# Online-softmax attention pooling folded into the second layer norm loop, with gate normalisation deferred past top-2 selection

A Trainium2 kernel in raw Bass, reviewed for correctness before it was run.

## The reference

~~~python
import numpy as np
import jax
import jax.numpy as jnp
def _softmax(x, axis=-1):
    return jax.nn.softmax(x, axis=axis)
def _gelu(x):
    return jax.nn.gelu(x, approximate=True)
def _silu(x):
    return jax.nn.silu(x)
def _sigmoid(x):
    return jax.nn.sigmoid(x)
def _layernorm(x, axis=-1, eps=1e-05):
    m = jnp.mean(x, axis=axis, keepdims=True)
    v = jnp.var(x, axis=axis, keepdims=True)
    return (x - m) / jnp.sqrt(v + eps)
def _scatter_add(tgt, idx, src, axis=0):
    return tgt.at[idx].add(src)
def _segment_sum(src, seg, n):
    return jax.ops.segment_sum(src, seg, n)
kernel_name = 'mk_gps_d1_gnn_r8_112815'
def setup_inputs(seed: int=0):
    np.random.seed(seed)
    _w = jnp.asarray
    def _rec_inputs():
        import jax
        import jax.numpy as jnp
        _gk = jax.random.key(seed)
        x = -0.0002117 + 1 * jax.random.normal(jax.random.fold_in(_gk, 1), (1250, 512), jnp.float32)
        _s = jax.random.randint(jax.random.fold_in(_gk, 2), (10000,), 0, 1250, jnp.int32)
        _d = jax.random.randint(jax.random.fold_in(_gk, 3), (10000,), 0, 1250, jnp.int32)
        _loop = jnp.arange(1250, dtype=jnp.int32)
        src = jnp.concatenate([_s, _d, _loop])
        dst = jnp.concatenate([_d, _s, _loop])
        _o = jnp.argsort(dst, stable=True)
        src = src[_o]
        dst = dst[_o]
        edge_weight = jax.random.uniform(jax.random.fold_in(_gk, 12), (21250,), jnp.float32, 0.0, 0.999999)
        return (x, src, dst, edge_weight)
    x, src, dst, edge_weight = _rec_inputs()
    def _L0_gnn_setup():
        import jax, jax.numpy as jnp
        import numpy as np
        N_NODES = 6250
        N_EDGES = 200000
        IN_F = 512
        OUT_F = 512
        key = jax.random.key(seed)
        k1, k2, k3, k4, k5 = jax.random.split(key, 5)
        input = jax.random.normal(k1, (N_NODES, IN_F), dtype=jnp.float32)
        edge_index = jax.random.randint(k2, (2, N_EDGES), 0, N_NODES, dtype=jnp.int64)
        edge_vals = jax.random.uniform(k3, (N_EDGES,), dtype=jnp.float32)
        stdv = 1.0 / np.sqrt(OUT_F)
        weight = jax.random.uniform(k4, (IN_F, OUT_F), dtype=jnp.float32, minval=-stdv, maxval=stdv)
        bias = jax.random.uniform(k5, (OUT_F,), dtype=jnp.float32, minval=-stdv, maxval=stdv)
        return {'input': input, 'edge_index': edge_index, 'edge_vals': edge_vals, 'weight': weight, 'bias': bias}
    _L0_gnn_all = _L0_gnn_setup()
    _L0_gnn_in = {k: v for k, v in _L0_gnn_all.items() if k in ('weight', 'bias')}
    del _L0_gnn_all
    def _L0_mix_setup():
        import jax, jax.numpy as jnp
        import numpy as np
        DIM = 512
        HEADS = 8
        DIM_HEAD = 64
        SLICE = 32
        INNER = HEADS * DIM_HEAD
        key = jax.random.key(seed)
        ks = jax.random.split(key, 8)
        B, N = (8, 1024)
        s = 0.02
        return {'x': jax.random.normal(ks[0], (B, N, DIM), dtype=jnp.float32), 'W_in': jax.random.normal(ks[1], (DIM, INNER), dtype=jnp.float32) * s, 'b_in': jnp.zeros((INNER,), dtype=jnp.float32), 'Wq': jax.random.normal(ks[2], (DIM_HEAD, SLICE), dtype=jnp.float32) * s, 'Wk': jax.random.normal(ks[3], (DIM_HEAD, SLICE), dtype=jnp.float32) * s, 'Wv': jax.random.normal(ks[4], (DIM_HEAD, DIM_HEAD), dtype=jnp.float32) * s, 'W_out': jax.random.normal(ks[5], (INNER, DIM), dtype=jnp.float32) * s, 'b_out': jnp.zeros((DIM,), dtype=jnp.float32)}
    _L0_mix_all = _L0_mix_setup()
    _L0_mix_in = {k: v for k, v in _L0_mix_all.items() if k in ('W_in', 'b_in', 'Wq', 'Wk', 'Wv', 'W_out', 'b_out')}
    del _L0_mix_all
    def _L0_ffn_setup():
        import jax, jax.numpy as jnp
        import numpy as np
        B, S, D = (32, 512, 512)
        E, H, O, K = (8, 256, 512, 2)
        key = jax.random.key(seed)
        ks = jax.random.split(key, 5)
        sc = lambda k, shape, scale: jax.random.normal(k, shape, jnp.float32) * scale
        return {'x': sc(ks[0], (B, S, D), 1.0), 'attn_w': sc(ks[1], (D, 1), 0.05), 'attn_b': jnp.zeros((1,), jnp.float32), 'gate_w': sc(ks[2], (D, E), 0.05), 'gate_b': jnp.zeros((E,), jnp.float32), 'w1': sc(ks[3], (E, D, H), 0.02), 'b1': jnp.zeros((E, H), jnp.float32), 'w2': sc(ks[4], (E, H, O), 0.02), 'b2': jnp.zeros((E, O), jnp.float32)}
    _L0_ffn_all = _L0_ffn_setup()
    _L0_ffn_in = {k: v for k, v in _L0_ffn_all.items() if k in ('attn_w', 'attn_b', 'gate_w', 'gate_b', 'w1', 'b1', 'w2', 'b2')}
    del _L0_ffn_all
    return {'x': x, 'src': src, 'dst': dst, 'edge_weight': edge_weight, 'L0_gnn_weight': _L0_gnn_in['weight'], 'L0_gnn_bias': _L0_gnn_in['bias'], 'L0_mix_W_in': _L0_mix_in['W_in'], 'L0_mix_b_in': _L0_mix_in['b_in'], 'L0_mix_Wq': _L0_mix_in['Wq'], 'L0_mix_Wk': _L0_mix_in['Wk'], 'L0_mix_Wv': _L0_mix_in['Wv'], 'L0_mix_W_out': _L0_mix_in['W_out'], 'L0_mix_b_out': _L0_mix_in['b_out'], 'L0_ffn_attn_w': _L0_ffn_in['attn_w'], 'L0_ffn_attn_b': _L0_ffn_in['attn_b'], 'L0_ffn_gate_w': _L0_ffn_in['gate_w'], 'L0_ffn_gate_b': _L0_ffn_in['gate_b'], 'L0_ffn_w1': _L0_ffn_in['w1'], 'L0_ffn_b1': _L0_ffn_in['b1'], 'L0_ffn_w2': _L0_ffn_in['w2'], 'L0_ffn_b2': _L0_ffn_in['b2']}
def reference(x, src, dst, edge_weight, L0_gnn_weight, L0_gnn_bias, L0_mix_W_in, L0_mix_b_in, L0_mix_Wq, L0_mix_Wk, L0_mix_Wv, L0_mix_W_out, L0_mix_b_out, L0_ffn_attn_w, L0_ffn_attn_b, L0_ffn_gate_w, L0_ffn_gate_b, L0_ffn_w1, L0_ffn_b1, L0_ffn_w2, L0_ffn_b2):
    import jax
    import jax.numpy as jnp
    def _L0_gnn_ref(input, edge_index, edge_vals, weight, bias):
        import jax, jax.numpy as jnp
        import numpy as np
        N_NODES = 6250
        N_EDGES = 200000
        IN_F = 512
        OUT_F = 512
        support = jnp.matmul(input, weight)
        dst, src = (edge_index[0], edge_index[1])
        messages = support[src] * edge_vals[:, None]
        output = jax.ops.segment_sum(messages, dst, num_segments=input.shape[0])
        return output + bias
    def _L0_mix_ref(x, W_in, b_in, Wq, Wk, Wv, W_out, b_out):
        import jax, jax.numpy as jnp
        import numpy as np
        DIM = 512
        HEADS = 8
        DIM_HEAD = 64
        SLICE = 32
        INNER = HEADS * DIM_HEAD
        B, N, C = x.shape
        x_mid = (x @ W_in + b_in).reshape(B, N, HEADS, DIM_HEAD).transpose(0, 2, 1, 3)
        q = x_mid @ Wq
        k = x_mid @ Wk
        v = x_mid @ Wv
        q = jax.nn.softmax(q, axis=-1)
        k = jax.nn.softmax(k, axis=-2)
        kv = jnp.einsum('bhns,bhnc->bhsc', k, v)
        qkv = jnp.einsum('bhns,bhsc->bhnc', q, kv)
        qkv = qkv.transpose(0, 2, 1, 3).reshape(B, N, INNER)
        return qkv @ W_out + b_out
    def _L0_ffn_ref(x, attn_w, attn_b, gate_w, gate_b, w1, b1, w2, b2):
        import jax, jax.numpy as jnp
        import numpy as np
        B, S, D = (32, 512, 512)
        E, H, O, K = (8, 256, 512, 2)
        scores = x @ attn_w + attn_b
        aw = jax.nn.softmax(scores, axis=1)
        pooled = jnp.sum(x * aw, axis=1)
        gates = jax.nn.softmax(pooled @ gate_w + gate_b, axis=-1)
        _, idx = jax.lax.top_k(gates, K)
        mask = jnp.sum(jax.nn.one_hot(idx, E, dtype=gates.dtype), axis=-2)
        g = gates * mask
        g = g / (jnp.sum(g, axis=-1, keepdims=True) + 1e-09)
        h = jax.nn.gelu(jnp.einsum('bsd,edh->ebsh', x, w1) + b1[:, None, None, :], approximate=False)
        eo = jax.nn.gelu(jnp.einsum('ebsh,eho->ebso', h, w2) + b2[:, None, None, :], approximate=False)
        return jnp.einsum('ebso,be->bso', eo, g)
    edge_index = jnp.stack([src, dst])
    xn = _layernorm(x, axis=-1)
    x = x + _L0_gnn_ref(xn, edge_index, edge_weight, L0_gnn_weight, L0_gnn_bias) + _L0_mix_ref(xn[None], L0_mix_W_in, L0_mix_b_in, L0_mix_Wq, L0_mix_Wk, L0_mix_Wv, L0_mix_W_out, L0_mix_b_out)[0]
    x = x + _L0_ffn_ref(_layernorm(x, axis=-1)[None], L0_ffn_attn_w, L0_ffn_attn_b, L0_ffn_gate_w, L0_ffn_gate_b, L0_ffn_w1, L0_ffn_b1, L0_ffn_w2, L0_ffn_b2)[0]
    return x
_drawn_inputs = setup_inputs
def setup_inputs(seed=0):
    import zlib
    import numpy as np
    out = dict(_drawn_inputs(seed))
    spreads = {'L0_mix_b_in': (0.0, 0.344),
     'L0_mix_b_out': (0.0, 0.1),
     'L0_ffn_gate_b': (0.0, 0.8),
     'L0_ffn_b1': (0.0, 0.8),
     'L0_ffn_b2': (0.0, 0.372)}
    factors = {'L0_gnn_bias': 3.875,
     'L0_mix_W_in': 8.0,
     'L0_mix_Wq': 8.0,
     'L0_mix_Wk': 8.0,
     'L0_mix_Wv': 3.404,
     'L0_mix_W_out': 3.378,
     'L0_ffn_w1': 3.306,
     'L0_ffn_w2': 3.092}
    for name, (base, spread) in spreads.items():
        noise = np.random.default_rng([zlib.crc32(name.encode()), seed]).standard_normal(out[name].shape)
        drawn = base * np.exp(spread * noise) if base else spread * noise
        out[name] = jnp.asarray(drawn.astype(out[name].dtype))
    for name, factor in factors.items():
        out[name] = (out[name] * factor).astype(out[name].dtype)
    return out
~~~

## The kernel before

This version passed the check below.

Parts that the change does not touch are left out, as marked.

~~~python
from contextlib import ExitStack
import numpy as np
import concourse.bass as bass
from concourse import mybir
ALU = mybir.AluOpType
ACT = mybir.ActivationFunctionType
AX = mybir.AxisListType
F32, F16, BF16 = mybir.dt.float32, mybir.dt.float16, mybir.dt.bfloat16
I32, U32 = mybir.dt.int32, mybir.dt.uint32
P = 128
EPS = 1e-5
FAR = -1e30
def build(nc, x, src, dst, edge_weight, gnn_w, gnn_b, w_in, b_in, wq, wk, wv, w_out, b_out,
          attn_w, attn_b, gate_w, gate_b, w1, b1, w2, b2, out):
    N, D = x.shape
    NE = src.shape[0]
    HD, SL = wq.shape
    NH = D // HD
    NX, _, H = w1.shape
    T = (N + P - 1) // P
    NP = T * P
    TAIL = N - (T - 1) * P
    C = D // P
    HC = H // P
    RB = 16
    SEG = P // RB
    SPAN = NP // SEG
    BY_SPAN = (1 << 21) // SPAN + 1
    NB = NP // RB
    WIN = 3
    WE = WIN * P
    NT = NB * WIN
    GB = 512 // SPAN
    NG = (NB + GB - 1) // GB
    EP = 125
    EC = NE // EP
    LOW = 8
    BH = NB // LOW
# ... lines 39 to 41 left out
    Q = 4
    RING = 3
    SLOTS = [2, 1, 1] * T + [3, 3, 4, 4, 3, 3]
    assert sum(SLOTS) * Q == NT
    adj = nc.dram_tensor("adjacency", (NP, NP), F32).ap()
    adj_blocks = adj.rearrange("(b r) (h l) -> b (r h) l", r=RB, h=SEG)
    ctx = ExitStack()
    with ctx:
        def sb(name, shape, dt=F32):
            return ctx.enter_context(nc.sbuf_tensor(name, shape, dt))
        def sem(name):
            return ctx.enter_context(nc.semaphore(name))
        bank = [ctx.enter_context(nc.psum_tensor(f"bank{i}", [P, 512], F32)) for i in range(8)]
# ... lines 55 to 108 left out
        mid_t = sb("mid_t", [P, C, P])
        def carve(space, at, rows, dims, dt=F32):
            n = int(np.prod(dims))
            words = n if dt in (F32, I32) else (n + 1) // 2
# ... lines 113 to 120 left out
        AT = adj_space[:].rearrange("p (t n) -> p t n", t=T)
# ... lines 122 to 129 left out
        src_w, at = carve(adj_space, at, NB, [WE], I32)
        t_i, at = carve(adj_space, at, NB, [4, WE], I32)
        key_w, at = carve(adj_space, at, NB, [WE])
        assert at <= T * NP
        x2_space = sb("x2_space", [P, C * NP])
        x2_t = x2_space[:].rearrange("p (c n) -> p c n", c=C)
        k_sb, at = carve(x2_space, 0, P, [T, D // 2])
        b_out_b = x2_space[:, at:at + D]
        kxn, at = carve(x2_space, at, P, [2, D])
        kxn_t, at = carve(x2_space, at, P, [C, 2, P])
        place_w, at = carve(x2_space, at, NB, [WE])
        assert at <= C * NP
        hot_space = sb("hot_space", [P, (RING * (3 * P + SPAN) + 2 * P) * Q // 2])
        hot_row, at = carve(hot_space, 0, P, [RING, 3, P, Q], BF16)
        hot_col, at = carve(hot_space, at, P, [RING, SPAN, Q], BF16)
        hot_key, at = carve(hot_space, at, P, [2, P, Q], BF16)
        wgt_r = stage[:].rearrange("p a b n -> p (a b n)")[:, 0:NT]
        junk, at = carve(hot_space, 0, P, [D])
        x_t_space = sb("x_t_space", [P, 2 * C * P])
        x_t, _ = carve(x_t_space, 0, P, [2, C, P])
        k_diag, at = carve(x_t_space, 0, P, [2, P])
        k_max, at = carve(x_t_space, at, P, [D // 2])
        z_sb, _ = carve(x_t_space, 0, P, [2, D])
        s = {}
        def S(name):
            if name not in s:
                s[name] = sem(name)
            return s[name]
        XT, SUP, QK, QT = [[(k, t) for t in range(T)] for k in ("x_t", "support", "qk", "q_t")]
        uses = [
            ["count", "edges"] + [("adj", g) for g in range(0, NG, 2)]
            + [("expert", i) for i in range(0, 2 * T, 4)],
            ["start", "weights"] + ["covered"] + [("adj", g) for g in range(1, NG, 2)]
            + [("expert", i) for i in range(1, 2 * T, 4)],
            ["two_vt", ("w_in_t", 0), ("w_in_t", 2), "b_qk_row"] + XT + ["k_max_t"]
            + [("x2_t", m) for m in range(0, T, 2)] + ["score_max"] + [("expert", i) for i in range(2, 2 * T, 4)],
            [("w_in_t", 1), ("w_in_t", 3), "b_qk"] + QT + ["k_max_b"]
# ... lines 167 to 178 left out
        drained = [sem(f"drained{b}") for b in range(8)]
        def pt(use):
            return bank[turn[use][0]]
        def wait_free(eng, use):
            b, n = turn[use]
            if n:
                eng.wait_ge(drained[b], n)
        def wait_filled(eng, use):
            b, n = turn[use]
            eng.wait_ge(filled[b], n + 1)
        def wait_drained(eng, use):
            b, n = turn[use]
            eng.wait_ge(drained[b], n + 1)
        def groups_ended(before, after):
            ends = [min((g + 1) * GB, NB) * WIN for g in range(NG)]
            return [g for g in range(NG) if before < ends[g] <= after]
        def slot_tiles(k):
            return Q * sum(SLOTS[:k]), Q * sum(SLOTS[:k + 1])
        g_idx = [sb(f"g_idx{i}", [1, 8], U32) for i in range(1)][0]
        scores = sb("scores", [P, T])
        aw_b = sb("aw_b", [P, D])
        ab_b = sb("ab_b", [P, 1])
        tiny = sb("tiny", [P, 64])
        gw_sb = sb("gw_sb", [P, C, NX])
        gb_row = sb("gb_row", [1, NX])
        pooled = sb("pooled", [P, C])
        gate_b2 = sb("gate_b2", [P, 2])
        hid = AT[:, 0:4, :]
        e_w1 = AT[:, 4:6, 0:C * H].rearrange("p e (c h) -> p e c h", c=C)
        e_w2 = AT[:, 6:8, 0:HC * D].rearrange("p e (c n) -> p e c n", c=HC)
        e_b2 = AT[:, 8, 0:2 * D].rearrange("p (e n) -> p e n", e=2)
        e_b1 = tiny[:, 32:32 + 2 * HC].rearrange("p (e c) -> p e c", e=2)
        pre = support[:, 0:4, :]
        post = support[:, 4:8, :]
        rep_iota = stage[:, 0, 0, 0:P]
        rep_row = stage[:, 0, 1, 0:P]
        rep_col = stage[:, 0, 2, :]
        rep_acc = stage[:, 1, 0, :]
        rep_key, at = carve(hot_space, 0, EP, [EC])
        rep_place, at = carve(hot_space, at, EP, [EC])
        block = ctx.enter_context(nc.Block())
        @block.sync
        def _(sp):
            as_list = lambda a: a.rearrange("(p c) -> p c", p=EP)
            sp.dma_start(dst_all[:], as_list(dst)).then_inc(S("dst_in"), 16)
            sp.wait_ge(S("x_pad"), 1)
# ... lines 225 to 235 left out
            sp.dma_start(aw_b[:], attn_w.rearrange("d o -> (d o)").partition_broadcast(P)).then_inc(S("gate_in"), 16)
            sp.dma_start(ab_b[:], attn_b.partition_broadcast(P)).then_inc(S("gate_in"), 16)
            sp.dma_start(gw_sb[:], gate_w.rearrange("(c p) e -> p c e", p=P)).then_inc(S("gate_in"), 16)
            sp.dma_start(gb_row[:], gate_b.rearrange("(o e) -> o e", o=1)).then_inc(S("gate_in"), 16)
            for g in range(NG):
                nb = min(GB, NB - g * GB)
# ... lines 242 to 256 left out
            for k in range(T):
                sp.dma_start(AT[:, k, :], adj[P * k:P * (k + 1), :]).then_inc(S(f"adj_in{k}"), 16)
            sp.wait_ge(S("chosen"), 1)
            wait_filled(sp, ("out", T - 1))
            for e in range(2):
# ... lines 262 to 275 left out
        @block.gpsimd
        def _(pool):
            pool.memset(x_sb[:, T - 1, :], 0.0).then_inc(S("x_pad"), 1)
            pool.iota(iota_i[:], [[1, SPAN]], base=0, channel_multiplier=0).then_inc(S("iota_i"), 1)
            pool.iota(part_i[:], [[0, 1]], base=0, channel_multiplier=1).then_inc(S("iota_i"), 1)
            pool.memset(two_qk[:], 0.0).then_inc(S("two_zero"), 1)
            pool.memset(two_v[:], 0.0).then_inc(S("two_zero"), 1)
            pool.memset(ident[:], 0.0).then_inc(S("const0"), 1)
            pool.memset(is_high[:], 0.0).then_inc(S("const0"), 1)
            pool.memset(above_high[:], 1.0).then_inc(S("const0"), 1)
            pool.memset(tail_far[:], 0.0).then_inc(S("const0"), 1)
            pool.wait_ge(S("const0"), 4)
            pool.affine_select(out=ident[:], in_=ident[:], compare_op=ALU.not_equal, fill=1.0, base=0,
                               pattern=[[-1, P]], channel_multiplier=1).then_inc(S("ident"), 1)
            pool.affine_select(out=is_high[:], in_=is_high[:], compare_op=ALU.not_equal, fill=1.0, base=0,
                               pattern=[[1, BH], [0, LOW]], channel_multiplier=-1).then_inc(S("digits"), 1)
            pool.affine_select(out=above_high[:], in_=above_high[:], compare_op=ALU.is_gt, fill=0.0, base=0,
                               pattern=[[1, BH], [0, LOW]], channel_multiplier=-1).then_inc(S("digits"), 1)
            pool.affine_select(out=tail_far[:], in_=tail_far[:], compare_op=ALU.is_ge, fill=FAR, base=TAIL - 1,
                               pattern=[[0, 1]], channel_multiplier=-1).then_inc(S("const"), 1)
            pool.memset(ones[:], 1.0).then_inc(S("const"), 1)
            pool.memset(mid_t[:], 0.0).then_inc(S("const"), 1)
            pool.wait_ge(S("starts"), 1)
# ... lines 299 to 302 left out
            pool.wait_ge(S("b_sum_in"), 32)
            pool.tensor_tensor(b_sum[:], b_sum[:], b_out_b, ALU.add).then_inc(S("b_sum"), 1)
            pool.wait_ge(S("b_sum"), 1)
            pool.wait_ge(S("normed"), T)
            for t in range(T):
                pool.tensor_tensor(x_sb[:, t, :], x_sb[:, t, :], b_sum[:], ALU.add).then_inc(S("x_biased"), 1)
        @block.tensor
        def _(pe):
            mm = nc.tensor.matmul
            def end(ins, use):
                ins.then_inc(filled[turn[use][0]], 1)
            pe.wait_ge(S("list_hot"), 2)
# ... lines 315 to 448 left out
            with pe.If(missing != 0):
                with pe.Fori(0, NB * EC) as n:
                    pe.wait_ge(S("rep_hot"), n + 1)
                    mm(bank[0][:, 0:SPAN], rep_row[:], rep_col[:], start=True, stop=True).then_inc(S("rep_done"), 1)
            with pe.Else():
                pe.nop()
# ... lines 455 to 478 left out
            for h in range(2):
# ... lines 480 to 483 left out
                end(last, ("z", h))
            def turn_x2(m):
                wait_free(pe, ("x2_t", m))
                pe.wait_ge(S("normed2"), m + 1)
# ... lines 488 to 491 left out
            for m in range(T + 2):
                if m < T:
                    wait_free(pe, ("out", m))
                    for k in range(T):
                        if m == 0:
                            pe.wait_ge(S(f"adj_in{k}"), 16)
                            wait_drained(pe, ("support", k))
                        mm(pt(("out", m))[:], AT[:, k, P * m:P * m + P], support[:, k, :], start=(k == 0), stop=False)
                    if m == 0:
                        wait_drained(pe, ("q_t", T - 1))
                    for h in range(2):
                        if m == 0:
                            wait_drained(pe, ("z", h))
                        last = mm(pt(("out", m))[:], q_t[:, h, P * m:P * m + P], z_sb[:, h, :],
                                  start=False, stop=(h == 1))
                    end(last, ("out", m))
                if m >= 2:
                    turn_x2(m - 2)
            wait_free(pe, "score_max")
            pe.wait_ge(S("score_top"), 1)
            end(nc.tensor.transpose(pt("score_max")[0:1, 0:P], tiny[:, 0:1], ident[:]), "score_max")
            wait_drained(pe, "score_max")
            wait_free(pe, "score_b")
            end(mm(pt("score_b")[:, 0:1], ones[0:1, :], tiny[0:1, 1:2], start=True, stop=True), "score_b")
            pe.wait_ge(S("score_exp"), 1)
            wait_free(pe, "pooled")
            for c in range(C):
                for t in range(T):
                    mm(pt("pooled")[:, c:c + 1], xn[:, t, P * c:P * c + P], scores[:, t:t + 1],
                       start=(t == 0), stop=(t == T - 1))
            end(mm(pt("pooled")[:, 8:9], ones[:], tiny[:, 3:4], start=True, stop=True), "pooled")
            wait_drained(pe, "pooled")
            wait_free(pe, "gates")
            for c in range(C):
                last = mm(pt("gates")[0:1, 0:NX], pooled[:, c:c + 1], gw_sb[:, c, :], start=(c == 0), stop=(c == C - 1))
            end(last, "gates")
            pe.wait_ge(S("shares"), 1)
            wait_free(pe, "gates_b")
            end(mm(pt("gates_b")[:, 0:2], ones[0:1, :], tiny[0:1, 24:26], start=True, stop=True), "gates_b")
            for i in range(12):
                e, half, chunk = i // 6, i // 3 % 2, i % 3
                n0, n1 = 512 * chunk, min(512 * (chunk + 1), NP)
                wait_free(pe, ("hid", i))
                if i % 6 == 0:
                    pe.wait_ge(S(f"w1_in{e}"), 16)
                    for m in (T - 1, T - 2):
                        wait_drained(pe, ("x2_t", m))
                for c in range(C):
                    last = mm(pt(("hid", i))[:, 0:n1 - n0], e_w1[:, e, c, half:H:HC], x2_t[:, c, n0:n1],
# ... lines 541 to 546 left out
                    if m == 0:
                        pe.wait_ge(S(f"w2_in{e}"), 16)
                        for i in range(6 * e, 6 * e + 6):
                            wait_drained(pe, ("hid", i))
                    for c in range(HC):
                        last = mm(pt(use)[:], hid[:, 2 * e + c, P * m:P * m + P], e_w2[:, e, c, :],
                                  start=(c == 0), stop=(c == HC - 1))
                    end(last, use)
        @block.scalar
        def _(act):
            cp = nc.scalar.copy
            def drain(use, out_ap, in_ap):
                wait_filled(act, use)
                cp(out_ap, in_ap).then_inc(drained[turn[use][0]], 1)
            def drain_x2(m):
                wait_filled(act, ("x2_t", m))
                cp(x2_t[:, :, P * m:P * m + P], pt(("x2_t", m))[:].rearrange("p (c n) -> p c n", c=C)
                   ).then_inc(drained[turn[("x2_t", m)][0]], 1)
            act.dma_start(w_in_sb[:], w_in.rearrange("(c p) n -> p c n", p=P)).then_inc(S("w_in_in"), 16)
            act.wait_ge(S("two_zero"), 2)
            for i in range(2):
                act.dma_start(two_qk[HD * i:HD * i + HD, 0, i, :], wq).then_inc(S("two_in"), 16)
                act.dma_start(two_qk[HD * i:HD * i + HD, 1, i, :], wk).then_inc(S("two_in"), 16)
                act.dma_start(two_v[HD * i:HD * i + HD, HD * i:HD * i + HD], wv).then_inc(S("two_in"), 16)
            act.dma_start(w_out_sb[:], w_out.rearrange("(c p) n -> p c n", p=P)).then_inc(S("w_out_in"), 16)
            act.dma_start(b_in_col[:], b_in.rearrange("(c p) -> p c", p=P),
                          allow_slow_non_contiguous=True).then_inc(S("b_in_in"), 16)
            drain("two_vt", two_vt[:], pt("two_vt")[:, 0:P])
            for p in range(C):
                drain(("w_in_t", p), w_in_t[:, p, :], pt(("w_in_t", p))[:])
            act.wait_ge(S("variances"), 1)
            act.wait_ge(S("eps"), 1)
            nc.scalar.activation(spread[:], moments[:, :, 1], ACT.Sqrt, bias=eps[:]).then_inc(S("spread"), 1)
            for p in range(C):
                drain(("w_vo", p), w_vo[:, p, :], pt(("w_vo", p))[:])
            for m in range(C):
                drain(("w_qk", m), w_qk[:, m, :], pt(("w_qk", m))[:])
            drain("b_qk_row", b_qk_row[:], pt("b_qk_row")[0:1, :])
            drain("b_qk", b_qk[:], pt("b_qk")[:])
            def groups(k):
                for g in groups_ended(*slot_tiles(k)):
                    nb = min(GB, NB - g * GB)
                    if g >= 2:
                        act.wait_ge(S(f"adj_out{g % 2}"), 16 * (g // 2))
                    drain(("adj", g), stage[:, g % 2, 0:nb, :].rearrange("p b l -> p (b l)"),
                          pt(("adj", g))[:, 0:nb * SPAN])
            for t in range(T + 2):
                if t < T:
                    if t >= 2:
                        wait_filled(act, ("qk", t - 2))
                    drain(("x_t", t), x_t[:, t % 2].rearrange("p c n -> p (c n)"), pt(("x_t", t))[:])
                    groups(3 * t)
# ... lines 599 to 601 left out
                if 1 <= t <= T:
                    act.wait_ge(S("q_less"), t)
                    nc.scalar.activation(q_buf[:, (t - 1) % 4, :], q_buf[:, (t - 1) % 4, :], ACT.Exp
                                         ).then_inc(S("q_exp"), 1)
                if t >= 2:
                    wait_filled(act, ("q_t", t - 2))
                    cp(q_t[:, :, P * (t - 2):P * (t - 1)],
                       pt(("q_t", t - 2))[:, 0:2 * P].rearrange("p (h n) -> p h n", h=2)
                       ).then_inc(drained[turn[("q_t", t - 2)][0]], 1)
            groups(3 * T)
            groups(3 * T + 1)
            act.wait_ge(S("k_less"), 1)
            nc.scalar.activation(k_sb[:], k_sb[:], ACT.Exp).then_inc(S("k_exp"), 1)
            for k in range(3 * T + 2, len(SLOTS)):
                groups(k)
            for i in range(2):
                drain(("kxn_t", i), kxn_t[:, 2 * i:2 * i + 2].rearrange("p c h n -> p (c h n)"), pt(("kxn_t", i))[:])
            for h in range(2):
                drain(("z", h), z_sb[:, h, :], pt(("z", h))[:])
            for m in range(T):
                act.wait_ge(S("moments2"), m + 1)
                nc.scalar.activation(spread[:, m:m + 1], moments[:, m, 1:2], ACT.Sqrt, bias=eps[:]
                                     ).then_inc(S("spread2"), 1)
                if m >= 2:
                    drain_x2(m - 2)
            drain_x2(T - 2)
            drain_x2(T - 1)
            act.wait_ge(S("score_far"), 1)
            nc.scalar.activation(scores[:], scores[:], ACT.Exp, bias=tiny[:, 2:3], accum_out=tiny[:, 3:4]
                                 ).then_inc(S("score_exp"), 1)
            act.wait_ge(S("gate_less"), 1)
            nc.scalar.activation(tiny[0:1, 8:8 + NX], tiny[0:1, 8:8 + NX], ACT.Exp, accum_out=tiny[0:1, 5:6]
                                 ).then_inc(S("gate_exp"), 1)
            for i in range(12):
                e, half, chunk = i // 6, i // 3 % 2, i % 3
                n0, n1 = 512 * chunk, min(512 * (chunk + 1), NP)
                wait_filled(act, ("hid", i))
                if i % 6 == 0:
                    act.wait_ge(S(f"b1_in{e}"), 16)
                nc.scalar.activation(hid[:, 2 * e + half, n0:n1], pt(("hid", i))[:, 0:n1 - n0], ACT.Gelu,
                                     bias=e_b1[:, e, half:half + 1]).then_inc(drained[turn[("hid", i)][0]], 1)
            for i in range(2 * T):
                act.wait_ge(S("pre"), i + 1)
                if i >= 4:
                    act.wait_ge(S("y_ready"), (i - 4) // 2 + 1)
                nc.scalar.activation(post[:, i % 4, :], pre[:, i % 4, :], ACT.Gelu).then_inc(S("post"), 1)
        @block.vector
        def _(v):
            link_count = [0]
            def link(ins):
                link_count[0] += 1
                ins.then_inc(S("v_link"), 1)
# ... lines 654 to 674 left out
            link(ts(base_f[:], part_f[:], float(P), None, ALU.mult))
            def moments_of(t):
                link(nc.vector.bn_stats(stats[:, t, :], x_sb[:, t, :]))
                return nc.vector.bn_aggr(moments[:, t, :], stats[:, t, :])
# ... lines 679 to 681 left out
            wait_filled(v, "count")
            nc.vector.tensor_copy(count_sb[:], pt("count")[0:BH, 0:LOW + 1]).then_inc(drained[0], 1)
            wait_filled(v, "start")
            link(tt(start_parts[:], pt("start")[0:NB, 0:LOW], low_mask[0:NB, :], ALU.mult))
            link(tr(start_f[:, 0:1], start_parts[:], AX.X, ALU.add))
            tt(start_f[:, 1:2], start_f[:, 0:1], pt("start")[0:NB, 16:17], ALU.add).then_inc(drained[1], 1)
            wait_drained(v, "start")
            ts(start_u[:], start_f[:, 1:2], float(NE - WE), None, ALU.min).then_inc(S("starts"), 1)
            for t in range(2, T):
                if t % 3 == 0 and t < T - 1:
# ... lines 692 to 709 left out
            link(tt(t_i[:, 2, :], t_i[:, 0, :], t_i[:, 1, :], ALU.bitwise_or))
            ts(key_w[:], t_i[:, 2, :], base_f[0:NB, :], None, ALU.subtract).then_inc(S("window_keys"), 1)
            nc.vector.scalar_tensor_tensor(out=place_w[:], in0=t_i[:, 1, :], scalar=float(-SPAN), in1=src_w[:],
                                           op0=ALU.mult, op1=ALU.add).then_inc(S("window_keys"), 1)
            link(ts(t_i[:, 0, :], dst_w[:], 4, None, ALU.logical_shift_right))
            link(ts(t_i[:, 1, :], t_i[:, 0, :], part_f[0:NB, :], None, ALU.is_equal))
            tr(covered[:], t_i[:, 1, :], AX.X, ALU.add).then_inc(S("window_keys"), 1)
            wait_filled(v, "edges")
            by_tile = lambda a: a.rearrange("p (c b) -> p c b", c=WIN)
            to_tile = lambda a: a.rearrange("p (b c) -> p c b", c=WIN)
            link(nc.vector.tensor_copy(to_tile(key_h[:]), by_tile(pt("edges")[:, 0:NT])))
            nc.vector.tensor_copy(to_tile(place_h[:]), by_tile(pt("edges")[:, NT:2 * NT])).then_inc(drained[0], 1)
            wait_drained(v, "edges")
            wait_filled(v, "weights")
            wgt = by_tile(pt("weights")[:, 0:NT])
            rest = by_tile(wgt_r)
            link(nc.vector.tensor_copy(to_tile(wgt_b[:, 0, :]), wgt))
            tt(rest, wgt, to_tile(wgt_b[:, 0, :]), ALU.subtract).then_inc(drained[1], 1)
            wait_drained(v, "weights")
            link(nc.vector.tensor_copy(to_tile(wgt_b[:, 1, :]), rest))
            link(tt(to_tile(wgt_b[:, 2, :]), rest, to_tile(wgt_b[:, 1, :]), ALU.subtract))
            wait_filled(v, "covered")
            link(ts(tiny[0:1, 60:61], pt("covered")[0:1, 0:1], -1.0, float(NE), ALU.mult, ALU.add))
            nc.vector.tensor_copy(missing_i[:], tiny[0:1, 60:61]).then_inc(drained[1], 1)
            wait_drained(v, "covered")
            v.sem_inc(S("missing_known"), 1)
            def edge_tiles(a, b):
                for lot in range(a // Q, b // Q):
                    slot, tiles = lot % RING, slice(Q * lot, Q * (lot + 1))
# ... lines 739 to 750 left out
                    tt(hot_row[:, slot], hot_key[:, lot % 2].unsqueeze(1).to_broadcast([P, 3, P, Q]),
                       wgt_b[:, :, tiles].unsqueeze(2).to_broadcast([P, 3, P, Q]), ALU.mult
                       ).then_inc(S("hot_ready"), 1)
            def softmax_q(t):
                wait_filled(v, ("qk", t))
                if t == 0:
# ... lines 757 to 760 left out
                tt(k_sb[:, t, :], pt(("qk", t))[:, D // 2:D], b_qk[:, D // 2:D], ALU.add
                   ).then_inc(drained[turn[("qk", t)][0]], 1)
                q = q_buf[:, t % 4, :].rearrange("p (h s) -> p h s", h=NH)
                link(tr(q_red[:, t, 0, :], q, AX.X, ALU.max))
                tt(q, q, q_red[:, t, 0, :].unsqueeze(2).to_broadcast([P, NH, SL]), ALU.subtract
                   ).then_inc(S("q_less"), 1)
            def share_q(t):
                v.wait_ge(S("q_exp"), t + 1)
                q = q_buf[:, t % 4, :].rearrange("p (h s) -> p h s", h=NH)
# ... lines 770 to 784 left out
            link(ts(k_sb[:, T - 1, :], k_sb[:, T - 1, :], tail_far[:], None, ALU.add))
            tr(k_max[:], k_sb[:].rearrange("p t n -> p n t"), AX.X, ALU.max).then_inc(S("k_max"), 1)
            edge_tiles(*slot_tiles(3 * T))
            wait_filled(v, "k_max_t")
            tr(k_max_t[:], pt("k_max_t")[:, 0:2 * P].rearrange("p (h n) -> p h n", h=2), AX.X, ALU.max
               ).then_inc(drained[turn["k_max_t"][0]], 1)
            wait_drained(v, "k_max_t")
            for h in range(2):
                ts(k_diag[:, h, :], ident[:], k_max_t[:, h:h + 1], None, ALU.mult).then_inc(S("k_diag"), 1)
            edge_tiles(*slot_tiles(3 * T + 1))
            wait_filled(v, "k_max_b")
            tt(k_sb[:], k_sb[:], pt("k_max_b")[:, 0:2 * P].unsqueeze(1).to_broadcast([P, T, 2 * P]), ALU.subtract
               ).then_inc(drained[turn["k_max_b"][0]], 1)
            wait_drained(v, "k_max_b")
            v.sem_inc(S("k_less"), 1)
# ... lines 800 to 806 left out
            with v.If(missing != 0):
                for half in range(2):
                    v.wait_ge(S(f"adj_out{half}"), 16 * ((NG + 1 - half) // 2))
                ts(hi_i[:], dst_all[:], 3, None, ALU.logical_shift_left).then_inc(S("rep_v"), 1)
                ts(lo_i[:], src_all[:], float(BY_SPAN), None, ALU.mult).then_inc(S("rep_v"), 1)
                v.wait_ge(S("rep_v"), 2)
                ts(lo_i[:], lo_i[:], 21, None, ALU.logical_shift_right).then_inc(S("rep_v"), 1)
                v.wait_ge(S("rep_v"), 3)
                tt(hi_i[:], hi_i[:], lo_i[:], ALU.bitwise_or).then_inc(S("rep_v"), 1)
                v.wait_ge(S("rep_v"), 4)
                nc.vector.tensor_copy(rep_key, hi_i[:]).then_inc(S("rep_v"), 1)
                nc.vector.scalar_tensor_tensor(out=rep_place, in0=lo_i[:], scalar=float(-SPAN), in1=src_all[:],
                                               op0=ALU.mult, op1=ALU.add).then_inc(S("rep_v"), 1)
                ts(rep_iota, iota_i[:, 0:P], float(-P), None, ALU.add).then_inc(S("rep_v"), 1)
                v.wait_ge(S("rep_v"), 7)
                with v.Fori(0, NB) as b:
                    nc.vector.memset(rep_acc, 0.0).then_inc(S("rep_zero"), 1)
                    v.wait_ge(S("rep_zero"), b + 1)
                    ts(rep_iota, rep_iota, float(P), None, ALU.add).then_inc(S("rep_moved"), 1)
                    with v.Fori(0, EC) as c:
                        v.wait_ge(S("rep_moved"), b + 1)
                        ts(rep_row[0:EP, :], rep_iota[0:EP, :], rep_key[:, bass.ds(c, 1)], None, ALU.is_equal)
                        ts(rep_col[0:EP, :], iota_i[0:EP, :], rep_place[:, bass.ds(c, 1)],
                           w_all[:, bass.ds(c, 1)], ALU.is_equal, ALU.mult).then_inc(S("rep_hot"), 1)
                        v.wait_ge(S("rep_done"), b * EC + c + 1)
                        tt(rep_acc, rep_acc, bank[0][:, 0:SPAN], ALU.add).then_inc(S("rep_added"), 1)
                        v.wait_ge(S("rep_added"), b * EC + c + 1)
                        v.nop()
# ... lines 835 to 839 left out
            wait_filled(v, "k_sum")
            nc.vector.reciprocal(k_inv[:], pt("k_sum")[:, 0:2]).then_inc(drained[turn["k_sum"][0]], 1)
            wait_drained(v, "k_sum")
            v.wait_ge(S("b_sum"), 1)
            for h in range(2):
                wait_filled(v, ("kxn", h))
                ts(kxn[:, h, :], pt(("kxn", h))[:], k_inv[:, h:h + 1], None, ALU.mult
                   ).then_inc(drained[turn[("kxn", h)][0]], 1)
            wait_filled(v, "mid_t")
            v.wait_ge(S("b_in_in"), 16)
            for p in range(C):
                for i in range(2):
                    rows = slice(HD * i, HD * i + HD)
                    col = 2 * SL * (p % 2) + SL * i
                    last = ts(mid_t[rows, p, col:col + SL], pt("mid_t")[rows, P * p + col:P * p + col + SL],
                              b_in_col[rows, p:p + 1], None, ALU.add)
                    if (p, i) == (C - 1, 1):
                        last.then_inc(drained[turn["mid_t"][0]], 1)
                    else:
                        link(last)
            v.wait_ge(S("x_biased"), T)
            v.wait_ge(S("gate_in"), 64)
            for m in range(T + 1):
                if m < T:
                    wait_filled(v, ("out", m))
                    tt(x_sb[:, m, :], x_sb[:, m, :], pt(("out", m))[:], ALU.add
                       ).then_inc(drained[turn[("out", m)][0]], 1)
                    wait_drained(v, ("out", m))
                    moments_of(m).then_inc(S("moments2"), 1)
                if m >= 1:
                    t = m - 1
                    v.wait_ge(S("spread2"), t + 1)
                    v.wait_ge(S("moments2"), t + 1)
                    link(nc.vector.reciprocal(rstd[:, t:t + 1], spread[:, t:t + 1]))
                    ts(xn[:, t, :], x_sb[:, t, :], moments[:, t, 0:1], rstd[:, t:t + 1], ALU.subtract, ALU.mult
                       ).then_inc(S("normed2"), 1)
                    v.wait_ge(S("normed2"), t + 1)
                    link(nc.vector.tensor_tensor_reduce(out=junk[:], in0=xn[:, t, :], in1=aw_b[:], scale=1.0, scalar=0.0,
                                                        op0=ALU.mult, op1=ALU.add, accum_out=scores[:, t:t + 1]))
            link(ts(scores[:], scores[:], ab_b[:], None, ALU.add))
            link(ts(scores[:, T - 1:T], scores[:, T - 1:T], tail_far[:], None, ALU.add))
            tr(tiny[:, 0:1], scores[:], AX.X, ALU.max).then_inc(S("score_top"), 1)
            wait_filled(v, "score_max")
            tr(tiny[0:1, 1:2], pt("score_max")[0:1, 0:P], AX.X, ALU.max).then_inc(drained[turn["score_max"][0]], 1)
            wait_filled(v, "score_b")
            ts(tiny[:, 2:3], pt("score_b")[:, 0:1], -1.0, None, ALU.mult).then_inc(drained[turn["score_b"][0]], 1)
            wait_drained(v, "score_b")
            v.sem_inc(S("score_far"), 1)
            wait_filled(v, "pooled")
            link(nc.vector.reciprocal(tiny[:, 4:5], pt("pooled")[:, 8:9]))
            ts(pooled[:], pt("pooled")[:, 0:C], tiny[:, 4:5], None, ALU.mult).then_inc(drained[turn["pooled"][0]], 1)
            wait_filled(v, "gates")
            tt(tiny[0:1, 8:8 + NX], pt("gates")[0:1, 0:NX], gb_row[:], ALU.add).then_inc(drained[turn["gates"][0]], 1)
            wait_drained(v, "gates")
            link(tr(tiny[0:1, 6:7], tiny[0:1, 8:8 + NX], AX.X, ALU.max))
            ts(tiny[0:1, 8:8 + NX], tiny[0:1, 8:8 + NX], tiny[0:1, 6:7], None, ALU.subtract).then_inc(S("gate_less"), 1)
            v.wait_ge(S("gate_exp"), 1)
            link(nc.vector.reciprocal(tiny[0:1, 7:8], tiny[0:1, 5:6]))
            link(ts(tiny[0:1, 8:8 + NX], tiny[0:1, 8:8 + NX], tiny[0:1, 7:8], None, ALU.mult))
            link(nc.vector.max(tiny[0:1, 16:24], tiny[0:1, 8:8 + NX]))
            nc.vector.max_index(g_idx[:], tiny[0:1, 16:24], tiny[0:1, 8:8 + NX]).then_inc(S("chosen"), 1)
            link(tt(tiny[0:1, 26:27], tiny[0:1, 16:17], tiny[0:1, 17:18], ALU.add))
            link(ts(tiny[0:1, 26:27], tiny[0:1, 26:27], 1e-9, None, ALU.add))
            link(nc.vector.reciprocal(tiny[0:1, 27:28], tiny[0:1, 26:27]))
            ts(tiny[0:1, 24:26], tiny[0:1, 16:18], tiny[0:1, 27:28], None, ALU.mult).then_inc(S("shares"), 1)
            wait_filled(v, "gates_b")
            nc.vector.tensor_copy(gate_b2[:], pt("gates_b")[:, 0:2]).then_inc(drained[turn["gates_b"][0]], 1)
            wait_drained(v, "gates_b")
            def combine(m):
                v.wait_ge(S("post"), 2 * m + 2)
                link(nc.vector.scalar_tensor_tensor(out=x_sb[:, m, :], in0=post[:, 2 * m % 4, :], scalar=gate_b2[:, 0:1],
                                                    in1=x_sb[:, m, :], op0=ALU.mult, op1=ALU.add))
                nc.vector.scalar_tensor_tensor(out=x_sb[:, m, :], in0=post[:, (2 * m + 1) % 4, :],
                                               scalar=gate_b2[:, 1:2], in1=x_sb[:, m, :], op0=ALU.mult,
                                               op1=ALU.add).then_inc(S("y_ready"), 1)
            for m in range(T):
                for e in range(2):
                    i = 2 * m + e
                    wait_filled(v, ("expert", i))
                    if m == 0:
# ... lines 920 to 922 left out
                    tt(pre[:, i % 4, :], pt(("expert", i))[:], e_b2[:, e, :], ALU.add
                       ).then_inc(drained[turn[("expert", i)][0]], 1)
                    wait_drained(v, ("expert", i))
                    v.sem_inc(S("pre"), 1)
# ... lines 927 to 929 left out
_INS = ["x", "src", "dst", "edge_weight", "L0_gnn_weight", "L0_gnn_bias", "L0_mix_W_in", "L0_mix_b_in", "L0_mix_Wq",
        "L0_mix_Wk", "L0_mix_Wv", "L0_mix_W_out", "L0_mix_b_out", "L0_ffn_attn_w", "L0_ffn_attn_b", "L0_ffn_gate_w",
        "L0_ffn_gate_b", "L0_ffn_w1", "L0_ffn_b1", "L0_ffn_w2", "L0_ffn_b2"]
def kernel(**inputs):
# ... lines 934 to 937 left out
    for name in _INS:
        a = np.ascontiguousarray(inputs[name])
        arrays[f"in_{name}"] = a
        args.append(nc.dram_tensor(f"in_{name}", a.shape, mybir.dt.from_np(a.dtype), kind="ExternalInput").ap())
    shape = tuple(inputs["x"].shape)
    args.append(nc.dram_tensor("out_y", shape, F32, kind="ExternalOutput").ap())
# ... lines 944 to 947 left out
~~~

## The change

The change replaces the pooling at the end of the second layer norm, which needed all scores before ten rounds of matmuls, with a running softmax per partition. For each tile the Vector engine keeps the negated running maximum in `neg`, the Scalar engine makes the two fade factors and the weighted tile, and the Vector engine folds them into `pool_acc` and `pool_sum`. After the loop one exponential per partition, `pool_share`, merges the partitions, so only five small matmuls remain. The gate logits take the 1/sum factor as they leave PSUM, and the top two are chosen on logits so that the expert weights can start loading before the softmax.

~~~diff
--- before.py
+++ after.py
@@ -144,8 +144,10 @@
         hot_col, at = carve(hot_space, at, P, [RING, SPAN, Q], BF16)
         hot_key, at = carve(hot_space, at, P, [2, P, Q], BF16)
         wgt_r = stage[:].rearrange("p a b n -> p (a b n)")[:, 0:NT]
         junk, at = carve(hot_space, 0, P, [D])
+        pool_acc, at = carve(hot_space, at, P, [D])
+        pool_add, at = carve(hot_space, at, P, [2, D])
         x_t_space = sb("x_t_space", [P, 2 * C * P])
         x_t, _ = carve(x_t_space, 0, P, [2, C, P])
         k_diag, at = carve(x_t_space, 0, P, [2, P])
         k_max, at = carve(x_t_space, at, P, [D // 2])
@@ -202,8 +204,12 @@
         gw_sb = sb("gw_sb", [P, C, NX])
         gb_row = sb("gb_row", [1, NX])
         pooled = sb("pooled", [P, C])
         gate_b2 = sb("gate_b2", [P, 2])
+        neg = sb("neg", [P, 2 * T + 1])
+        fade = sb("fade", [P, T, 2])
+        pool_sum = sb("pool_sum", [P, 1])
+        pool_share = sb("pool_share", [P, 1])
         hid = AT[:, 0:4, :]
         e_w1 = AT[:, 4:6, 0:C * H].rearrange("p e (c h) -> p e c h", c=C)
         e_w2 = AT[:, 6:8, 0:HC * D].rearrange("p e (c n) -> p e c n", c=HC)
         e_b2 = AT[:, 8, 0:2 * D].rearrange("p (e n) -> p e n", e=2)
@@ -507,20 +513,19 @@
                     end(last, ("out", m))
                 if m >= 2:
                     turn_x2(m - 2)
             wait_free(pe, "score_max")
-            pe.wait_ge(S("score_top"), 1)
-            end(nc.tensor.transpose(pt("score_max")[0:1, 0:P], tiny[:, 0:1], ident[:]), "score_max")
+            pe.wait_ge(S("score_top"), T)
+            end(nc.tensor.transpose(pt("score_max")[0:1, 0:P], neg[:, 2 * T:2 * T + 1], ident[:]), "score_max")
             wait_drained(pe, "score_max")
             wait_free(pe, "score_b")
             end(mm(pt("score_b")[:, 0:1], ones[0:1, :], tiny[0:1, 1:2], start=True, stop=True), "score_b")
-            pe.wait_ge(S("score_exp"), 1)
+            pe.wait_ge(S("pool_share"), 1)
+            pe.wait_ge(S("pool_added"), 2 * T - 2)
             wait_free(pe, "pooled")
             for c in range(C):
-                for t in range(T):
-                    mm(pt("pooled")[:, c:c + 1], xn[:, t, P * c:P * c + P], scores[:, t:t + 1],
-                       start=(t == 0), stop=(t == T - 1))
-            end(mm(pt("pooled")[:, 8:9], ones[:], tiny[:, 3:4], start=True, stop=True), "pooled")
+                mm(pt("pooled")[:, c:c + 1], pool_acc[:, P * c:P * c + P], pool_share[:], start=True, stop=True)
+            end(mm(pt("pooled")[0:1, 8:9], pool_share[:], pool_sum[:], start=True, stop=True), "pooled")
             wait_drained(pe, "pooled")
             wait_free(pe, "gates")
             for c in range(C):
                 last = mm(pt("gates")[0:1, 0:NX], pooled[:, c:c + 1], gw_sb[:, c, :], start=(c == 0), stop=(c == C - 1))
@@ -561,8 +566,19 @@
             def drain_x2(m):
                 wait_filled(act, ("x2_t", m))
                 cp(x2_t[:, :, P * m:P * m + P], pt(("x2_t", m))[:].rearrange("p (c n) -> p c n", c=C)
                    ).then_inc(drained[turn[("x2_t", m)][0]], 1)
+            def pool_tile(t):
+                if t == 0:
+                    return
+                act.wait_ge(S("score_top"), t + 1)
+                nc.scalar.activation(fade[:, t, :], neg[:, 2 * t:2 * t + 2], ACT.Exp, bias=neg[:, 2 * t + 2:2 * t + 3],
+                                     scale=-1.0).then_inc(S("fade"), 1)
+                act.wait_ge(S("fade"), t)
+                if t >= 3:
+                    act.wait_ge(S("pool_added"), 2 * (t - 2))
+                nc.scalar.activation(pool_add[:, t % 2, :], xn[:, t, :], ACT.Identity, scale=fade[:, t, 1:2]
+                                     ).then_inc(S("pool_add"), 1)
             act.dma_start(w_in_sb[:], w_in.rearrange("(c p) n -> p c n", p=P)).then_inc(S("w_in_in"), 16)
             act.wait_ge(S("two_zero"), 2)
             for i in range(2):
                 act.dma_start(two_qk[HD * i:HD * i + HD, 0, i, :], wq).then_inc(S("two_in"), 16)
@@ -623,16 +639,20 @@
                 nc.scalar.activation(spread[:, m:m + 1], moments[:, m, 1:2], ACT.Sqrt, bias=eps[:]
                                      ).then_inc(S("spread2"), 1)
                 if m >= 2:
                     drain_x2(m - 2)
+                    pool_tile(m - 2)
+            pool_tile(T - 2)
             drain_x2(T - 2)
             drain_x2(T - 1)
+            pool_tile(T - 1)
             act.wait_ge(S("score_far"), 1)
-            nc.scalar.activation(scores[:], scores[:], ACT.Exp, bias=tiny[:, 2:3], accum_out=tiny[:, 3:4]
-                                 ).then_inc(S("score_exp"), 1)
+            nc.scalar.activation(pool_share[:], neg[:, 2 * T:2 * T + 1], ACT.Exp, bias=tiny[:, 2:3], scale=-1.0
+                                 ).then_inc(S("pool_share"), 1)
             act.wait_ge(S("gate_less"), 1)
             nc.scalar.activation(tiny[0:1, 8:8 + NX], tiny[0:1, 8:8 + NX], ACT.Exp, accum_out=tiny[0:1, 5:6]
                                  ).then_inc(S("gate_exp"), 1)
+            nc.scalar.activation(tiny[0:1, 16:18], tiny[0:1, 16:18], ACT.Exp).then_inc(S("gate_exp"), 1)
             for i in range(12):
                 e, half, chunk = i // 6, i // 3 % 2, i % 3
                 n0, n1 = 512 * chunk, min(512 * (chunk + 1), NP)
                 wait_filled(act, ("hid", i))
@@ -856,8 +876,21 @@
                     if (p, i) == (C - 1, 1):
                         last.then_inc(drained[turn["mid_t"][0]], 1)
                     else:
                         link(last)
+            def pool_update(t):
+                v.wait_ge(S("pool_add"), t)
+                if t == 1:
+                    before, total = xn[:, 0, :], ones[:, 0:1]
+                else:
+                    before, total = pool_acc, pool_sum[:]
+                    v.wait_ge(S("pool_added"), 2 * (t - 1))
+                nc.vector.scalar_tensor_tensor(out=pool_acc, in0=before, scalar=fade[:, t, 0:1],
+                                               in1=pool_add[:, t % 2, :], op0=ALU.mult, op1=ALU.add
+                                               ).then_inc(S("pool_added"), 1)
+                nc.vector.scalar_tensor_tensor(out=pool_sum[:], in0=total, scalar=fade[:, t, 0:1],
+                                               in1=fade[:, t, 1:2], op0=ALU.mult, op1=ALU.add
+                                               ).then_inc(S("pool_added"), 1)
             v.wait_ge(S("x_biased"), T)
             v.wait_ge(S("gate_in"), 64)
             for m in range(T + 1):
                 if m < T:
@@ -875,30 +908,42 @@
                        ).then_inc(S("normed2"), 1)
                     v.wait_ge(S("normed2"), t + 1)
                     link(nc.vector.tensor_tensor_reduce(out=junk[:], in0=xn[:, t, :], in1=aw_b[:], scale=1.0, scalar=0.0,
                                                         op0=ALU.mult, op1=ALU.add, accum_out=scores[:, t:t + 1]))
-            link(ts(scores[:], scores[:], ab_b[:], None, ALU.add))
-            link(ts(scores[:, T - 1:T], scores[:, T - 1:T], tail_far[:], None, ALU.add))
-            tr(tiny[:, 0:1], scores[:], AX.X, ALU.max).then_inc(S("score_top"), 1)
+                    link(ts(neg[:, 2 * t + 1:2 * t + 2], scores[:, t:t + 1], ab_b[:], -1.0, ALU.add, ALU.mult))
+                    if t == T - 1:
+                        link(ts(neg[:, 2 * t + 1:2 * t + 2], neg[:, 2 * t + 1:2 * t + 2], tail_far[:], None,
+                                ALU.subtract))
+                    before = 2 * t if t else 1
+                    tt(neg[:, 2 * t + 2:2 * t + 3], neg[:, before:before + 1], neg[:, 2 * t + 1:2 * t + 2], ALU.min
+                       ).then_inc(S("score_top"), 1)
+                    v.wait_ge(S("score_top"), t + 1)
+                    if t >= 2:
+                        pool_update(t - 1)
             wait_filled(v, "score_max")
-            tr(tiny[0:1, 1:2], pt("score_max")[0:1, 0:P], AX.X, ALU.max).then_inc(drained[turn["score_max"][0]], 1)
+            tr(tiny[0:1, 1:2], pt("score_max")[0:1, 0:P], AX.X, ALU.min).then_inc(drained[turn["score_max"][0]], 1)
+            pool_update(T - 1)
             wait_filled(v, "score_b")
-            ts(tiny[:, 2:3], pt("score_b")[:, 0:1], -1.0, None, ALU.mult).then_inc(drained[turn["score_b"][0]], 1)
+            nc.vector.tensor_copy(tiny[:, 2:3], pt("score_b")[:, 0:1]).then_inc(drained[turn["score_b"][0]], 1)
             wait_drained(v, "score_b")
             v.sem_inc(S("score_far"), 1)
             wait_filled(v, "pooled")
-            link(nc.vector.reciprocal(tiny[:, 4:5], pt("pooled")[:, 8:9]))
-            ts(pooled[:], pt("pooled")[:, 0:C], tiny[:, 4:5], None, ALU.mult).then_inc(drained[turn["pooled"][0]], 1)
+            nc.vector.tensor_copy(pooled[:], pt("pooled")[:, 0:C]).then_inc(S("pooled"), 1)
+            nc.vector.reciprocal(tiny[0:1, 4:5], pt("pooled")[0:1, 8:9]).then_inc(drained[turn["pooled"][0]], 1)
+            wait_drained(v, "pooled")
             wait_filled(v, "gates")
-            tt(tiny[0:1, 8:8 + NX], pt("gates")[0:1, 0:NX], gb_row[:], ALU.add).then_inc(drained[turn["gates"][0]], 1)
+            nc.vector.scalar_tensor_tensor(out=tiny[0:1, 8:8 + NX], in0=pt("gates")[0:1, 0:NX], scalar=tiny[0:1, 4:5],
+                                           in1=gb_row[:], op0=ALU.mult, op1=ALU.add
+                                           ).then_inc(drained[turn["gates"][0]], 1)
             wait_drained(v, "gates")
-            link(tr(tiny[0:1, 6:7], tiny[0:1, 8:8 + NX], AX.X, ALU.max))
-            ts(tiny[0:1, 8:8 + NX], tiny[0:1, 8:8 + NX], tiny[0:1, 6:7], None, ALU.subtract).then_inc(S("gate_less"), 1)
-            v.wait_ge(S("gate_exp"), 1)
-            link(nc.vector.reciprocal(tiny[0:1, 7:8], tiny[0:1, 5:6]))
-            link(ts(tiny[0:1, 8:8 + NX], tiny[0:1, 8:8 + NX], tiny[0:1, 7:8], None, ALU.mult))
             link(nc.vector.max(tiny[0:1, 16:24], tiny[0:1, 8:8 + NX]))
             nc.vector.max_index(g_idx[:], tiny[0:1, 16:24], tiny[0:1, 8:8 + NX]).then_inc(S("chosen"), 1)
+            link(nc.vector.tensor_copy(tiny[0:1, 6:7], tiny[0:1, 16:17]))
+            v.wait_ge(S("chosen"), 1)
+            ts(tiny[0:1, 8:24], tiny[0:1, 8:24], tiny[0:1, 6:7], None, ALU.subtract).then_inc(S("gate_less"), 1)
+            v.wait_ge(S("gate_exp"), 2)
+            link(nc.vector.reciprocal(tiny[0:1, 7:8], tiny[0:1, 5:6]))
+            link(ts(tiny[0:1, 16:18], tiny[0:1, 16:18], tiny[0:1, 7:8], None, ALU.mult))
             link(tt(tiny[0:1, 26:27], tiny[0:1, 16:17], tiny[0:1, 17:18], ALU.add))
             link(ts(tiny[0:1, 26:27], tiny[0:1, 26:27], 1e-9, None, ALU.add))
             link(nc.vector.reciprocal(tiny[0:1, 27:28], tiny[0:1, 26:27]))
             ts(tiny[0:1, 24:26], tiny[0:1, 16:18], tiny[0:1, 27:28], None, ALU.mult).then_inc(S("shares"), 1)
~~~

## The check

The check is the build for the chip, then a run in the instruction-level simulator with its race detector on. The run must end, and the outputs must be finite and agree with the reference within bounds. The ways it can end:

A. it passes
B. a data race: two accesses to the same memory (SBUF, PSUM or DRAM) that nothing orders, a PSUM bank conflict among them
C. a semaphore race: a wait that different increments can meet, or an increment or clear that is not ordered with a wait and can change what the wait sees
D. deadlock or hang: instructions wait on each other for ever, whether the build finds the cycle, the simulator stops, or the run times out
E. NaN or inf turns up in an output or on the way
F. wrong values: finite, but they differ from the reference by more than the check allows
G. a read of memory that was never written or still holds another tile's data, or an access out of bounds
H. the build refuses the kernel: no space, an operand or instruction that the hardware rules do not allow, or a check of the builder such as low-precision accumulation
I. the chip stops the program with an error

## The review, before the run

Sizes: T=10, D=512, C=4, NX=8.

**Space and aliasing.** `hot_space` has (3·(384+160)+256)·4/2 = 3776 words. `junk`, `pool_acc` and `pool_add` end at word 2048, over old `hot_row` slots. PE's last reads of those slots precede the `out` matmuls the Vector engine waits for. ACT has drained every `adj` group and also waits on `score_top`. Safe. `neg`, `fade`, `pool_sum` and `pool_share` add about 172 bytes per partition. The remaining SBUF margin cannot be read from the listing.

**Uninitialised reads.** `neg` column 0 and `fade[:, 0]` are never written. `pool_tile(0)` returns early, tile 0 uses `before = ... else 1`, and updates start at t=1 from `xn[:, 0, :]` and `ones`. Neither gap is read.

**Algebra.**
- `fade` is exp(-neg[2t:2t+2] + neg[2t+2]), which gives exp(M_old−M_new) and exp(s−M_new).
- Tail rows get neg=+1e30, so their weight is 0.
- `pool_share` is exp(M_p−M) with `tiny[:, 2:3]` = −M. The min reduction and plain copy carry the right sign.
- The logits are pooled·(1/sum)+bias, and top-2 on logits matches top-2 on softmax.
- `tiny[16:18]` becomes exp(l−max), then is divided by the sum in `tiny[5:6]`.

**Semaphores.**
- `score_top`: 10 increments, and PE waits for T.
- `fade` and `pool_add`: one per t=1..9. ACT waits `fade` ≥ t before Identity, so `pool_add` ≥ t covers both products.
- `pool_added`: 9 updates × 2 = 18, and PE waits 2T−2 = 18. Each update first waits 2(t−1), so no even threshold can be met early.
- `pool_add` slot t%2: tile 3 waits for 2 and tile 9 for 14, which is update t−2 complete.
- `gate_exp`: two increments, wait 2. `chosen` is waited before `tiny[8:24]` is overwritten, protecting `max_index`.

**Deadlock.** Vector trip m ends in `pool_update(m-2)`. That needs ACT's `pool_tile(m-2)` in its trip m. ACT there needs `moments2` m+1 (already given), PE's `turn_x2(m-2)` (needs `normed2` m−1, previous trip), `score_top` m−1 (previous trip) and `pool_added` 2(m−4) (two trips ago). At the end, update 8 needs `pool_tile(8)`, placed before the last two x2 drains. Update 9 follows the score_max reduction and needs only ACT's remaining drains. No cycle.

**PSUM.** The five pooled matmuls each use start=True on separate columns and never accumulate afterwards. Clearing bits does not clear data, as the Trainium skill's "PSUM — Partial Sum Buffer" states. `drained` for this bank is still incremented once.

**Operands.** Each new Vector instruction has at most one PSUM input. Identity with a per-partition scale and Exp with immediate scale and pointer bias are ordinary activations.

**Least trusted place.** `tensor_copy(pooled[:], ...)` increments `S("pooled")`, which nothing waits on. PE reads `pooled` after `wait_drained(pe, "pooled")`, and that is raised by the next Vector instruction, the reciprocal. The order therefore rests on Vector instructions completing in issue order. The same holds for the copy's read of the bank against PE's next use of it.

The Trainium skill's "TensorE: Matmul & The Clock Gate" calls the Vector queue strict FIFO. PE already relies on this kind of order, with one increment on the last of many matmuls. The repair path also writes `rep_row` without an increment ahead of `rep_col`. An ordering by engine position covers the copy, so a pass is likelier. Against that, the author links the independent `mid_t` writes one by one, as if each completion had to be observed. If the detector demands that, it reports a race on `pooled`. Waiting on `S("pooled")` in PE, and in the Vector queue before the reciprocal, would remove the doubt.

The same-engine chains through `neg`, `fade`, `pool_acc` and `tiny` each have a wait or a `link`.

Chances: A 67%, B 20%, C 2%, D 3%, E 1%, F 2%, G 1%, H 4%, I 0%.

Forecast: A

## The result

The version passed the check.

## An earlier try

An earlier version of this change deadlocked:

~~~text
DeadlockException: Deadlock detected!
simulate(): machine quiescent with 15 timeline(s) still parked — deadlock:
  core 0 I-165: parked on SemWait { wait: SyncWait { sync_type: semaphore, id: 141, ant_name: Some("chosen"), wait_mode: sem_ge_imm, wait_value: Some(1), wait_reg: None }, receive_overhead_ns: 0 }
  core 0 I-2090: parked on DeviceAcquire { device: Engine { engine: PE, component: WAIT_STAGE }, role: OTHER, parts: DeviceParts { mask: 65535, mode: 0 } }
  core 0 I-2090: parked on SemWait { wait: SyncWait { sync_type: semaphore, id: 111, ant_name: Some("drained3"), wait_mode: sem_ge_imm, wait_value: Some(19), wait_reg: None }, receive_overhead_ns: 29 }
  core 0 I-2093: parked on DeviceAcquire { device: Engine { engine: PE, component: WAIT_STAGE }, role: OTHER, parts: DeviceParts { mask: 65535, mode: 0 } }
  core 0 I-2552: parked on SemWait { wait: SyncWait { sync_type: semaphore, id: 192, ant_name: Some("score_far"), wait_mode: sem_ge_imm, wait_value: Some(1), wait_reg: None }, receive_overhead_ns: 8 }
  core 0 I-2554: parked on DeviceAcquire { device: Engine { engine: Activation, component: WAIT_STAGE }, role: OTHER, parts: DeviceParts { mask: 65535, mode: 0 } }
[cut]
~~~

From that version to this one:

~~~diff
--- before.py
+++ after.py
@@ -637,23 +637,23 @@
             for m in range(T):
                 act.wait_ge(S("moments2"), m + 1)
                 nc.scalar.activation(spread[:, m:m + 1], moments[:, m, 1:2], ACT.Sqrt, bias=eps[:]
                                      ).then_inc(S("spread2"), 1)
                 if m >= 2:
                     drain_x2(m - 2)
                     pool_tile(m - 2)
             pool_tile(T - 2)
             drain_x2(T - 2)
+            drain_x2(T - 1)
             pool_tile(T - 1)
             act.wait_ge(S("score_far"), 1)
             nc.scalar.activation(pool_share[:], neg[:, 2 * T:2 * T + 1], ACT.Exp, bias=tiny[:, 2:3], scale=-1.0
                                  ).then_inc(S("pool_share"), 1)
-            drain_x2(T - 1)
             act.wait_ge(S("gate_less"), 1)
             nc.scalar.activation(tiny[0:1, 8:8 + NX], tiny[0:1, 8:8 + NX], ACT.Exp, accum_out=tiny[0:1, 5:6]
                                  ).then_inc(S("gate_exp"), 1)
             nc.scalar.activation(tiny[0:1, 16:18], tiny[0:1, 16:18], ACT.Exp).then_inc(S("gate_exp"), 1)
             for i in range(12):
                 e, half, chunk = i // 6, i // 3 % 2, i % 3
                 n0, n1 = 512 * chunk, min(512 * (chunk + 1), NP)
                 wait_filled(act, ("hid", i))
                 if i % 6 == 0:
~~~

## Which parts matter

Each of these was run through the same check:

- the change without its part at lines 879 to 901 (from `link(ts(scores[:], scores[:], ab_b[:], None, ALU.add))`) of the kernel before: deadlocked ("DeadlockException: Deadlock detected! / simulate(): machine quiescent with 17 timeline(s) still parked — deadlock: /   core 0 I-165: parked on SemWait { wait: SyncWait { sync_type: semaphore, id: 141, ant_name: Some("chosen"), wait_mode: sem_ge_imm, wait_value: Some(1), wait_reg: None }, receive_overhead_ns: 0 }")

## Why

Both runs printed beside this version ended in a deadlock: the waits across Vector, Scalar and PE are the part those runs test.

**Tail order on the Scalar engine.** The earlier try differed from this version in one placement: `drain_x2(T - 1)` stood after `act.wait_ge(S("score_far"), 1)` and the `pool_share` activation.
- Scalar, in that order: `pool_tile(T - 1)`, the wait on `score_far`, then the drain.
- PE, in code order: `turn_x2(T - 1)` in its last trip, the score_max transpose, `wait_free(pe, "score_b")`, then the matmul that fills score_b.
- Vector, in code order: the score_max reduction, `pool_update(T - 1)`, `wait_filled(v, "score_b")`, the copy, then `v.sem_inc(S("score_far"), 1)`.

The trace shows Scalar parked on `score_far` ≥ 1 and PE parked on `drained3` ≥ 19. The fourth list in `uses` starts with 3 uses, then `QT` (10) and `"k_max_b"`, which is 14. Five odd-numbered x2_t tiles, the last being tile 9, bring it to 19, and score_b would come next. The rest of that list is left out, so this count is a fit and not a proof. The cycle is then: Scalar holds the last x2_t drain behind `score_far`, Vector needs score_b filled, and PE needs that drain.

Moving the drain ahead of `pool_tile(T - 1)` opens the cycle. It needs PE's last `turn_x2`, which as printed waits on `normed2` ≥ T and, through `wait_free`, on earlier drains of its bank. Vector raises `normed2` to T in its last trip, before `pool_update(T - 2)`.

**The running fold.** Scalar's trip m, from m = 3, does `pool_tile(m - 2)`, which waits for `score_top` m−1. Vector gives that in its own trip m−1. `pool_tile(t)` from t = 3 waits for `pool_added` 2(t−2), so the `t % 2` slot of `pool_add` is free again. Vector's `pool_update(t)` waits for `pool_add` ≥ t, and Scalar waits for `fade` ≥ t before the Identity, so both factors are ready too. Nine updates of two increments give the 18 that PE waits for in `2 * T - 2`.

The run without the Vector part deadlocked. The old code raises `score_top` once, after the loop. Scalar's trip 3 then parks in `pool_tile(1)` wanting 2, so `spread2` stops at 4. Vector would park in trip 5 wanting 5. The printed line names only the later victim, the wait on `chosen`; the rest is read from the code.

**Never-written columns.** `neg[:, 0]` and `fade[:, 0, :]` stay unwritten. `before = 2 * t if t else 1` and the early return in `pool_tile` avoid them. Using column 0 at t = 0 would read unwritten memory (not run).

**Gate slice.** `ts(tiny[0:1, 8:24], ...)` overwrites the maxima, so the scalar is first copied to `tiny[0:1, 6:7]`, and `v.wait_ge(S("chosen"), 1)` lets `max_index` finish. `gate_exp` is awaited at 2 because both exponentials must land. Waiting for 1 would leave the second unordered (not run).

**The pooled copy.** PE reads `pooled` after `wait_drained(pe, "pooled")`, raised by the reciprocal that follows the copy on the Vector engine. Nothing shown waits on `S("pooled")`. The pass shows the race detector accepts this order. No run shows which rule lets it.

**Numbers.** The outputs agree with the reference within the check's bounds for these inputs. The pooling reaches them only through the gates, so that the signs and merge factors are right rests mainly on the algebra in the review. No run on other inputs is shown.

## On a chip

The read of `pooled` on PE rests on the Vector copy having landed when the next Vector instruction's increment arrives. PE does not wait on the copy's own increment, so the pass leaves open whether that order holds on silicon. The loop now also alternates Sqrt and Exp on the Scalar engine, which the Trainium skill's "ScalarE: Activation LUTs" places in different table sets at about 2.7 µs per switch, a cost a pass says nothing about.

## The review in hindsight

The forecast was right. Of its checks, 18 for `pool_added`, `fade` before Identity, the `t % 2` reuse, and `pool_tile(8)` ahead of the last two drains all stand, as does the space and aliasing check as far as the code is printed.

There is a real gap in the deadlock paragraph. It ends "Update 9 follows the score_max reduction and needs only ACT's remaining drains. No cycle." It never followed `score_far` through score_b to `wait_free(pe, "score_b")`, which waits on earlier drains of its bank. The earlier try deadlocked on that tail. The order `drain_x2(T - 1)` before `act.wait_ge(S("score_far"), 1)` was the line to check. D got 3% while B got 20% on the `pooled` copy, which the detector accepted.

## What to carry to other kernels

When a wait is put into an engine's in-order stream, or a drain is moved behind one, list every drain or increment that stands behind the wait, and ask whether whoever satisfies it needs one of them, for instance through a shared PSUM bank's free count. Here the place of one drain in the Scalar engine's stream was the whole difference between a deadlock and a pass. When a per-trip handshake replaces a single signal, producer and consumer parts must change together: leaving the producer's part out deadlocked.
